# A change to a kernel

A Trainium2 kernel in raw Bass. Each change is traced through the code before it is run; then its result is given, and at the end why.

## The inputs

From the reference program:

~~~python
kernel_name = 'mk_prb_d4_jaxref_r8_e63c30'
~~~

The reference program's inputs, by name, type and shape:

~~~text
L0_attn_x: float32 [4, 1024, 128]
L0_attn_W: float32 [128, 128]
L0_attn_bias: float32 [128]
L0_ffn_W_r: float32 [128, 128]
L0_ffn_W_k: float32 [128, 128]
L0_ffn_W_v: float32 [128, 128]
L0_ffn_mu_r: float32 [128]
L0_ffn_mu_k: float32 [128]
L1_attn_qkv: float32 [128, 3, 16, 64]
L1_attn_out_w: float32 [16, 64, 128]
L1_attn_rpe_bias: float32 [16, 256]
L1_ffn_gate_w: float32 [128, 8]
L1_ffn_gate_b: float32 [8]
L1_ffn_w1: float32 [8, 128, 512]
L1_ffn_b1: float32 [8, 512]
L1_ffn_w2: float32 [8, 512, 128]
L1_ffn_b2: float32 [8, 128]
L1_ffn_ln_g: float32 [128]
L1_ffn_ln_b: float32 [128]
L2_attn_Wq: float32 [128, 128]
L2_attn_Wk: float32 [128, 128]
L2_attn_Wv: float32 [128, 128]
L2_attn_Wo: float32 [128, 128]
L2_ffn_router_w: float32 [128, 8]
L2_ffn_router_b: float32 [8]
L2_ffn_w1: float32 [8, 128, 512]
L2_ffn_b1: float32 [8, 512]
L2_ffn_w2: float32 [8, 512, 128]
L2_ffn_b2: float32 [8, 128]
L2_ffn_ow1: float32 [128, 512]
L2_ffn_ob1: float32 [512]
L2_ffn_ow2: float32 [512, 128]
L2_ffn_ob2: float32 [128]
L3_attn_conv_w: float32 [128, 1, 3]
L3_attn_maa_x: float32 [128]
L3_attn_maa_w: float32 [128]
L3_attn_maa_k: float32 [128]
L3_attn_maa_v: float32 [128]
L3_attn_maa_r: float32 [128]
L3_attn_maa_g: float32 [128]
L3_attn_maa_w1: float32 [128, 160]
L3_attn_maa_w2: float32 [5, 32, 128]
L3_attn_time_decay: float32 [128]
L3_attn_decay_w1: float32 [128, 64]
L3_attn_decay_w2: float32 [64, 128]
L3_attn_Wr: float32 [128, 128]
L3_attn_Wk: float32 [128, 128]
L3_attn_Wv: float32 [128, 128]
L3_attn_Wg: float32 [128, 128]
L3_attn_Wo: float32 [128, 128]
L3_attn_ln_w: float32 [128]
L3_attn_ln_b: float32 [128]
L3_attn_gate_w: float32 [128, 128]
L3_attn_gate_b: float32 [128]
L3_ffn_W_r: float32 [128, 128]
L3_ffn_W_k: float32 [128, 128]
L3_ffn_W_v: float32 [128, 128]
L3_ffn_mu_r: float32 [128]
L3_ffn_mu_k: float32 [128]
~~~

## The kernel

This version passes the check below. Parts that the changes do not touch are left out, as marked.

~~~python
import concourse.bass as bass
from concourse import mybir
from contextlib import ExitStack
import numpy as np
F32 = mybir.dt.float32
BF16 = mybir.dt.bfloat16
U32 = mybir.dt.uint32
I32 = mybir.dt.int32
ALU = mybir.AluOpType
ACT = mybir.ActivationFunctionType
AX = mybir.AxisListType
P = 128
B, T = 4, 1024
# ... lines 14 to 16 left out
CH = 512
# ... lines 18 to 23 left out
    def sb(self, name, shape, dt=F32):
        return self.ctx.enter_context(self.nc.sbuf_tensor(f"{self.tag}_{name}", shape, dt))
    def ps(self, name, shape=(P, CH), dt=F32):
        return self.ctx.enter_context(self.nc.psum_tensor(f"{self.tag}_{name}", list(shape), dt))
    def sem(self, name):
        s = self.nc.alloc_semaphore(f"{self.tag}_{name}")
        self.sems.append(s)
        return s
# ... lines 32 to 35 left out
def load_columns(sp, sem, dst, src, lo=0, hi=None):
    hi = hi or src.shape[1]
    cuts = list(range(lo, hi, 2048)) + [hi]
# ... lines 39 to 42 left out
    ph = Phase(nc, "init")
    loaded, made = ph.sem("loaded"), ph.sem("made")
    small_in, blank, scanned, filled, cut = (ph.sem(n) for n in ("smallin", "blank", "scanned", "filled", "cut"))
# ... lines 46 to 107 left out
    ph = Phase(nc, tag)
    X, XNT = G["X"], G["XNT"]
    stats = ph.sb("stats", [P, NT, 6])
    mean, half, sq, m2, var, sd, rstd = (ph.sb(n, [P, NT]) for n in ("mean", "half", "sq", "m2", "var", "sd", "rstd"))
# ... lines 112 to 146 left out
            def scaled(h):
                dve.wait_ge(rstd_done, h + 1)
                for c in range(h * H // CT, (h + 1) * H // CT):
                    for n in range(c * CT, (c + 1) * CT):
                        ins = scale(dve, n)
                    ins.then_inc(xn_dve, 1)
# ... lines 153 to 186 left out
    ph = Phase(nc, tag)
# ... lines 188 to 190 left out
    dx, xr, xk, sig, kr, k2, prod, delta = (ph.sb(n, [P, 2, CH]) for n in ("dx", "xr", "xk", "sig", "kr", "k2", "prod", "delta"))
# ... lines 192 to 199 left out
    dx_done, mixed, rk_done, sig_done, relu_done, k2_done, v_done, prod_done, delta_done, tr_done, x_done, wc_psum, wc_done = (
        ph.sem(n) for n in names)
# ... lines 202 to 206 left out
            def mix(c):
                s = c % 2
                dve.tensor_tensor(dx[:, s, :], tokens(c, 1), tokens(c, 0), ALU.subtract).then_inc(dx_done, 1)
                if c >= 2:
                    dve.wait_ge(rk_done, c - 1)
                dve.wait_ge(dx_done, c + 1)
                dve.scalar_tensor_tensor(xr[:, s, :], dx[:, s, :], mu_r, tokens(c, 0), ALU.mult, ALU.add)
                dve.scalar_tensor_tensor(xk[:, s, :], dx[:, s, :], mu_k, tokens(c, 0), ALU.mult, ALU.add).then_inc(mixed, 1)
# ... lines 215 to 227 left out
            def add(c):
                dve.wait_ge(tr_done, c + 1)
                rows = X[:, c * CT:(c + 1) * CT, :]
                dve.tensor_tensor(rows, rows, pst[c % NV][:, :].rearrange("p (k d) -> p k d", k=CT), ALU.add).then_inc(x_done, 1)
# ... lines 232 to 300 left out
def attention(nc, G, tag, wq_all, wk_all, wv_all, wo_all, tab, scale, w1, w2, trips, sp_extra, pool_extra, join=None):
    ph = Phase(nc, tag)
# ... lines 303 to 330 left out
    pA, pC = ([ph.ps(f"{n}{h}") for h in range(2)] for n in "AC")
    pair = ph.ps("B", (P, HG, CH))
# ... lines 333 to 336 left out
    pP = ph.ps("P")
# ... lines 338 to 341 left out
    t_ps, t_sb_a, t_sb_d, pv_ps, o_sb, y_ps, x_sb = (
        ph.sem(n) for n in ("tps", "tsba", "tsbd", "pvps", "osb", "yps", "xsb"))
# ... lines 344 to 717 left out
            def add(bank, p, j, hook):
                if p < 0:
                    return
                if join:
                    join["settled"](dve, hook)
                dve.wait_ge(y_ps, p * 2 + j + 1)
                b = p % B
                xv = groups(X[:, b * TT:(b + 1) * TT, :].rearrange("p (g k) d -> p g (k d)", g=4), j)
                dve.tensor_tensor(xv, xv, bank[:, :].rearrange("p (g t) -> p g t", g=2), ALU.add).then_inc(x_sb, 1)
# ... lines 727 to 765 left out
    ph = Phase(nc, "a2")
# ... lines 767 to 772 left out
    NS = 3
    mix = G["XR"][:, :, :].rearrange("p a b -> p (a b)").rearrange("p (i t c) -> p i t c", i=IT, t=TT)
# ... lines 775 to 809 left out
    e_ps, e_sb, weighed, o_sb, r_inv = (ph.sem(n) for n in ("eps", "esb", "weighed", "osb", "rinvs"))
# ... lines 811 to 814 left out
        half, first_n, without = (0, 0, OUT1) if n < MAXIMA else (1, MAXIMA, OUT0)
# ... lines 816 to 831 left out
    ring = {}
    def take(*use):
        ring[use] = len(ring)
    def take_pair(it, pair):
        for half in range(2):
# ... lines 837 to 1090 left out
    ph = Phase(nc, "a2o")
    X = G["X"]
    mix = G["XR"][:, :, :].rearrange("p a b -> p (a b)").rearrange("p (i t c) -> p i t c", i=4 * B, t=TT)
    rows = ph.sb("rows", [P, 2, CT, 4, 32])
    mT = ph.sb("mT", [P, 2, CH])
    pT = [ph.ps(f"T{i}") for i in range(2)]
    pY = [ph.ps(f"Y{i}") for i in range(2)]
    r_sb, t_ps, t_sb, y_ps, y_sb = (ph.sem(n) for n in ("rsb", "tps", "tsb", "yps", "ysb"))
# ... lines 1099 to 1146 left out
    ph = Phase(nc, "f1r")
    XNT, XR = G["XNT"], G["XR"]
    E, W, TL = 8, R["width"], R["tiles"]
# ... lines 1150 to 1152 left out
    io, lgt, mx, both, cum, tot, run, pos = (ph.sb(n, wide) for n in ("io", "lgt", "mx", "both", "cum", "tot", "run", "pos"))
# ... lines 1154 to 1160 left out
    count, first = ph.sb("count", [P, E]), ph.sb("first", [P, E])
# ... lines 1162 to 1165 left out
    pL, pC, pD, pE = (ph.ps(n) for n in ("L", "C", "D", "E"))
    const, own, bias_sb, bias_ps, lg_ps, both_sb, cnt_ps, dif_sb, ex_sb = (
        ph.sem(n) for n in ("const", "own", "biassb", "biasps", "lgps", "bothsb", "cntps", "difsb", "exsb"))
    ends_sb, ends_ps, past_sb, eid_ps, rows_out = (
        ph.sem(n) for n in ("endssb", "endsps", "pastsb", "eidps", "rowsout"))
# ... lines 1171 to 1275 left out
    ph = Phase(nc, "f1t")
    FC, NW = 4, 3
    W, TL = R["width"], R["tiles"]
# ... lines 1279 to 1288 left out
    pY = [ph.ps(f"Y{i}", (P, P)) for i in range(2)]
# ... lines 1290 to 1292 left out
    w_ok, b_ok, x_ps, x_sb, up, gelu, down, sum_sb, y_sb, spread_ps, spread_sb = (
        ph.sem(n) for n in ("wok", "bok", "xps", "xsb", "up", "gelu", "down", "sumsb", "ysb", "spreadps", "spreadsb"))
# ... lines 1295 to 1396 left out
def routing(nc, G, layer):
    W, TL = P + 1, 2 * NT + 8
    def sb(name, shape, dt):
        return layer.enter_context(nc.sbuf_tensor("f1" + name, shape, dt))
# ... lines 1401 to 1403 left out
    R["rows"] = nc.dram_tensor("f1_rows", [N, P], F32).ap()
# ... lines 1405 to 1407 left out
    R["ring_in"] = [nc.alloc_semaphore(f"f1_ringin{n}") for n in range(3)]
    R["sent"] = [nc.alloc_semaphore(f"f1_sent{n}") for n in range(3)]
    return R
def dispatch(R):
    ring, ring_in, sent = R["ring"], R["ring_in"], R["sent"]
# ... lines 1413 to 1425 left out
def collect(G, R, wts, join):
    def fetch(sp):
        G["in2_n"] = load_columns(sp, G["in2"], G["WB"], wts[1])
        join["load"](sp)
    def gather(pool, k):
        c, t = divmod(k, NT)
        place = bass.IndirectOffsetOnAxis(ap=R["slot"][:, c, t:t + 1], axis=0)
        if c == 0:
            pool.indirect_dma_start(out=R["acc"][:, t, :], out_offset=None, in_=R["outs"][:, :], in_offset=place)\
                .then_inc(R["gathered"], 16)
        else:
            if t == 0:
                pool.wait_ge(R["gathered"], 16 * NT)
            pool.indirect_dma_start(out=R["acc"][:, t, :], out_offset=None, in_=R["outs"][:, :], in_offset=place,
                                    compute_op=ALU.add).then_inc(R["joined"], 16)
    return fetch, gather
def moe_join(nc, G, rows, R, free):
# ... lines 1443 to 1450 left out
    mean, half, sq, m2, var, sd, rstd, shift = (carve(NT) for _ in range(8))
# ... lines 1452 to 1464 left out
    def vector(dve, step, x_sb, outputs):
# ... lines 1466 to 1491 left out
        if 0 <= pair < PAIRS and part == 2:
            xv = X[:, 2 * pair:2 * pair + 2, :]
# ... lines 1494 to 1517 left out
def front(nc, G, rw, rb, w1, b1, w2, b2, ow1, ob1, ow2, rows, buf, ybuf, wq, wk, wv, V9, qstack, kstack, scale, R):
    ph = Phase(nc, "f2")
    X, XNT, XR = G["X"], G["XNT"], G["XR"]
    E, FC, CAP = 8, 4, 160
    SL = E * CAP
    ST = SL // P
# ... lines 1524 to 1542 left out
        ph.sb(n, [P, NT]) for n in ("eid", "rank", "valid", "inval", "spare", "slot", "scf", "gaf", "tmp"))
# ... lines 1544 to 1547 left out
    pY = [ph.ps(f"Y{i}") for i in range(2)]
# ... lines 1549 to 1552 left out
        ph.sem(n) for n in ("biassb", "biasps", "lgps", "own", "onehot", "cntps", "slots"))
    o_up, o_relu, o_down, o_sum, o_add = (ph.sem(n) for n in ("oup", "orelu", "odown", "osum", "oadd"))
    v_ps, v_sb, j_ps, j_high, j_rest, j_mid, j_low = (
        ph.sem(n) for n in ("vps", "vsb", "jps", "jhigh", "jrest", "jmid", "jlow"))
    parts_out = [ph.sem(f"partsout{n}") for n in range(NP)]
    bt_ps, bt_sb, up, act_up, dve_up, down, act_down, yt_ps, yt_sb = (
        ph.sem(n) for n in ("btps", "btsb", "up", "actup", "dveup", "down", "actdown", "ytps", "ytsb"))
    SR = qstack.shape[1]
# ... lines 1561 to 1563 left out
    groups = [list(range(k, min(k + CT, ST))) for k in range(0, ST, CT)]
# ... lines 1565 to 1568 left out
    with nc.Block() as block:
        @block.sync
        def _(sp):
# ... lines 1572 to 1576 left out
            for j in range(1, JOBS, 2):
                b, s, _, place = job(j)
                stack = (qstack, kstack)[s]
                for a in range(3):
                    sp.wait_ge((j_high, j_mid, j_low)[a], j + 1)
                    for n, pair in enumerate(PAIRS):
                        if pair[s] == a:
                            dst = bass.AP(stack.tensor, (b * 16 * SR + n * 8) * T, [[SR * T, 16], [T, 8], [1, T]])
# ... lines 1585 to 1610 left out
        def _(pe):
# ... lines 1612 to 1702 left out
            def turn(n):
                group = groups[n]
# ... lines 1705 to 1725 left out
        def _(act):
# ... lines 1727 to 1738 left out
            def high(j):
                b, s, half, place = job(j)
# ... lines 1741 to 1743 left out
                act.activation(parts[:, place, 0, half * CH:(half + 1) * CH], pS[j % 2][:, :], ACT.Copy,
                               scale=(scale, 1.0)[s]).then_inc(j_high, 1)
# ... lines 1746 to 1770 left out
        def _(dve):
# ... lines 1772 to 1789 left out
            def split(j):
                b, s, half, place = job(j)
                cols = slice(half * CH, (half + 1) * CH)
# ... lines 1793 to 1871 left out
def wkv(nc, G, tag, w, mixer, spare, out):
    ph = Phase(nc, tag)
    X, XNT = G["X"], G["XNT"]
    HK = 8
    GN_EPS = 1e-5 * 64
    NS = B * HK
    spare = list(spare)
    def tile(name, pair=False):
# ... lines 1880 to 1892 stand in the diff
    pC = [ph.ps(f"C{i}") for i in range(2)]
    mw_r, mw_k, mw_v, mu_r, mu_k = mixer
    EARLY = 4
    SLOT = (0, 1, 2, 0, 0, 1, 2, 0)
    LAST_IN = (None, None, None, 0, 3, 1, 2, 4)
# ... lines 1898 to 1904 stand in the diff
        ph.sem(n) for n in ("ldx", "lmixed", "lrk", "lrelu", "lk2", "lsig", "lv", "ldelta", "ltr", "lx"))
    stored = ph.sem("stored")
    rows_out = out.rearrange("(n p) d -> p n d", p=P)
    consts, ca_sb, x5_sb, dec_sb, xv_sb, rs_sb, g1_sb, g2_sb, gn_sb, yg_sb = (
        ph.sem(n) for n in ("consts", "casb", "x5sb", "decsb", "xvsb", "rssb", "g1sb", "g2sb", "gnsb", "ygsb"))
    dx1, dx2, xv1, ln_sb, de_sb, yc_sb = (ph.sem(n) for n in ("dx1", "dx2", "xv1", "lnsb", "desb", "ycsb"))
    v_ps, kv_ps, scanned, sum_sb, sr_sb, y_ps, c_ps = (
        ph.sem(n) for n in ("vps", "kvps", "scanned", "sumsb", "srsb", "yps", "cps"))
    KINDS = ("t5a", "t5b", "gate", "m_w", "m_k", "d1", "m_v", "d2", "m_r", "k", "m_g", "r", "g", "cen", "var", "out")
# ... lines 1914 to 1934 stand in the diff
        return XNT[:, b, by + h * CH:by + (h + 1) * CH]
    with nc.Block() as block:
        @block.sync
        def _(sp):
            def store(c, n):
                sp.dma_start(rows_out[:, c * CT:(c + n) * CT, :], X[:, c * CT:(c + n) * CT, :]).then_inc(stored, 16)
            sp.wait_ge(l_x, EARLY)
            for b in range(2):
                sp.wait_ge(emptied["out"], 2 * b + 2)
# ... lines 1944 to 1949 left out
            sp.wait_ge(emptied["out"], 7)
            sp.wait_ge(l_x, 7)
            store(6, 1)
            sp.wait_ge(emptied["out"], 8)
            sp.wait_ge(l_x, 8)
            store(7, 1)
# ... lines 1956 to 2008 stand in the diff
                elif kind == "var":
                    pe.wait_ge(emptied["cen"], count)
                    ins = pe.matmul(out[:, :], w["mean8"], sq[:, cut], start=True, stop=True)
                else:
                    pe.wait_ge(gn_sb, b + 1)
                    for t in range(CT):
# ... lines 2015 to 2020 stand in the diff
                    pe.wait_ge(xv_sb, 2 * b + 2)
                if n >= 2:
                    pe.wait_ge(scanned, n - 1)
                else:
                    pe.wait_ge(l_x, EARLY)
                for cut in cuts:
                    ins = pe.matmul(pV[n % 2][:, cut], w["Wv8"][:, v * P:(v + 1) * P], xv[b % 2][:, cut], start=True, stop=True)
# ... lines 2028 to 2046 stand in the diff
                if LAST_IN[c] is not None:
                    pe.wait_ge(l_x, LAST_IN[c] + 1)
                if c >= EARLY:
                    pe.wait_ge(scanned, NS)
# ... lines 2051 to 2056 left out
            def turn(c):
                s = SLOT[c]
                pe.wait_ge(l_delta, c + 1)
                for t in range(CT):
# ... lines 2061 to 2090 stand in the diff
                for v in range(HK):
# ... lines 2092 to 2109 stand in the diff
            turn(4)
# ... lines 2111 to 2117 stand in the diff
        @block.scalar
# ... lines 2119 to 2137 stand in the diff
                        ins = act.copy(k[s][:, cut], src[:, :])
                    elif kind == "r":
                        ins = act.copy(r[s][:, cut], src[:, :])
                    elif kind == "g":
                        ins = act.activation(g[s][:, cut], src[:, :], ACT.Silu)
                    elif kind == "cen":
                        act.copy(yc[:, cut], src[:, :]).then_inc(yc_sb, 1)
                        ins = act.activation(sq[:, cut], src[:, :], ACT.Square)
                    else:
                        ins = act.activation(rs[:, cut], src[:, :], ACT.Ln, bias=eps[:, 0:1])
                    ins.then_inc(emptied[kind], 1)
            def decay(b):
                act.wait_ge(emptied["d2"], 2 * b + 2)
                act.activation(dec[b % 2][:, :], dec[b % 2][:, :], ACT.Exp, scale=-1.0).then_inc(dec_sb, 1)
            def deviation(b):
                act.wait_ge(emptied["var"], 2 * b + 2)
                act.activation(rs[:, :], rs[:, :], ACT.Exp, scale=-0.5).then_inc(rs_sb, 1)
            def shape(b):
                act.wait_ge(g1_sb, b + 1)
                act.activation(sq[:, :], yc[:, :], ACT.Identity, bias=w["ln_b"], scale=w["ln_w"]).then_inc(g2_sb, 1)
            def chunk(c):
                s = SLOT[c]
                act.wait_ge(l_rk, c + 1)
                if c == EARLY:
                    act.wait_ge(sum_sb, NS)
                act.activation(mkr[s], low[s], ACT.Relu).then_inc(l_relu, 1)
# ... lines 2164 to 2170 stand in the diff
            chunk(0)
            evacuate("t5a", 0)
            evacuate("t5b", 0)
            chunk(1)
            evacuate("gate", 0)
            chunk(2)
            evacuate("d1", 0)
# ... lines 2178 to 2206 stand in the diff
            evacuate("var", B - 1)
            deviation(B - 1)
# ... lines 2209 to 2212 left out
        def _(dve):
            def begin(b):
# ... lines 2215 to 2241 stand in the diff
                dve.wait_ge(rs_sb, b + 1)
                dve.wait_ge(yc_sb, 2 * b + 2)
                dve.tensor_tensor(yc[:, :], yc[:, :], rs[:, :], ALU.mult).then_inc(g1_sb, 1)
            def final(b):
                dve.wait_ge(g2_sb, b + 1)
                dve.wait_ge(emptied["g"], 2 * b + 2)
                dve.tensor_tensor(yg[:, :], sq[:, :], g[b % 2][:, :], ALU.mult).then_inc(gn_sb, 1)
# ... lines 2249 to 2256 left out
            dve.tensor_scalar(less[:, :], w["conv_w"][:, 1:2], -1.0, None, ALU.add).then_inc(consts, 1)
# ... lines 2258 to 2265 left out
            def weighed(c):
                s = SLOT[c]
                dve.wait_ge(l_v, c + 1)
                dve.wait_ge(l_sig, c + 1)
                if LAST_IN[c] is not None:
                    dve.wait_ge(l_tr, LAST_IN[c] + 1)
                dve.tensor_tensor(mdelta[s], msig[s], low[s], ALU.mult).then_inc(l_delta, 1)
            def collect(c):
                rows = X[:, c * CT:(c + 1) * CT, :]
                dve.wait_ge(l_tr, c + 1)
                if c == EARLY:
                    dve.wait_ge(emptied["out"], 2 * B - 2)
                dve.tensor_tensor(rows, rows, high[SLOT[c]].rearrange("p (k d) -> p k d", k=CT), ALU.add).then_inc(l_x, 1)
            dve.wait_ge(consts, 3)
            interpolate(0)
# ... lines 2281 to 2299 stand in the diff
                for v in range(HK):
                    n, s = b * HK + v, v % 2
                    dve.wait_ge(v_ps, n + 1)
                    if v == 0:
# ... lines 2304 to 2327 stand in the diff
            interpolate(5)
            interpolate(6)
            weighed(4)
            interpolate(7)
            collect(4)
            weighed(5)
# ... lines 2334 to 2344 left out
def pack(inputs):
    a = {k: np.asarray(v) for k, v in inputs.items()}
    cols, at = [[], [], []], {}
    def put(name, m, part=0):
        m = np.asarray(m)
        if m.shape[0] < P:
            m = np.concatenate([m, np.zeros((P - m.shape[0], m.shape[1]), m.dtype)], 0)
        at[name] = (part, sum(c.shape[1] for c in cols[part]), m.shape[1])
        cols[part].append(m)
# ... lines 2354 to 2373 left out
    put("rb", a["L2_ffn_router_b"].reshape(8, 1), 1)
    put("x1", a["L2_ffn_w1"].transpose(1, 0, 2).reshape(P, 4096), 1)
    put("xb1", a["L2_ffn_b1"].reshape(32, P).T, 1)
    put("x2", a["L2_ffn_w2"].reshape(32, P, P).transpose(1, 0, 2).reshape(P, 4096), 1)
    put("xb2", a["L2_ffn_b2"].T, 1)
    put("ow1", a["L2_ffn_ow1"], 1)
# ... lines 2380 to 2398 stand in the diff
    with ExitStack() as ctx:
        def sb(name, shape, dt=F32):
            return ctx.enter_context(nc.sbuf_tensor(name, shape, dt))
# ... lines 2402 to 2407 left out
        def w(name, rows=P):
            part, lo, n = at[name]
            return (G["WA"], G["WB"], G["WA"])[part][0:rows, lo:lo + n]
        tab1 = nc.dram_tensor("tab1", [16, P - 1 + T], F32).ap()
        qstack = nc.dram_tensor("qstack", [B * 16, 54, T], BF16).ap()
        kstack = nc.dram_tensor("kstack", [B * 16, 54, T], BF16).ap()
# ... lines 2414 to 2434 left out
        if "2" in stages:
            buf = nc.dram_tensor("slots", [8 * 160 + N, P], F32).ap()
            ybuf = nc.dram_tensor("slot_out", [8 * 160 + 1, P], F32).ap()
            with nc.sbuf_tensor("V9", [P, 4 * B, 4, TT, 9], F32) as V9, nc.sbuf_tensor("f2place", [P, NT], U32) as place:
# ... lines 2439 to 2445 left out
        layernorm(nc, G, "n3", lambda sp: sp.wait_ge(in3, load_columns(sp, in3, G["WA"], wts[2])))
        if "3" in stages:
# ... lines 2448 to 2454 stand in the diff
            spare += [rows[:, lo:lo + T] for lo in range(0, NT * P, T)]
            wkv(nc, G, "a3", aw, tuple(w("L3" + n) for n in ("W_r", "W_k", "W_v", "mu_r", "mu_k")), spare, out)
# ... lines 2457 to 2468 left out
~~~

## The check

Each version is built for the chip and then run in the instruction-level simulator with its race detector on. The run must end, and the outputs must be finite and agree with the reference within bounds. A version can fail by a data race, a semaphore race, a deadlock, NaN or inf, wrong values, a read of memory that it has not written, or a refusal by the build. The simulator fills memory that was never written with NaN and refuses most reads of bytes that still belong to an earlier tile.

## Change 1, to the kernel above

~~~diff
--- before.py
+++ after.py
@@ -1880,13 +1880,14 @@
         if pair:
             return [tile(f"{name}{i}") for i in range(2)]
         return spare.pop() if spare else ph.sb(name, [P, T])
-    r, k, dec, g, gate, xv = (tile(n, True) for n in ("r", "k", "dec", "g", "gate", "xv"))
-    ca, dx, x5, t5a, xw, xk, xr, xg = (tile(n) for n in ("ca", "dx", "x5", "t5a", "xw", "xk", "xr", "xg"))
+    r, k, dec, g, gate, xv, dx = (tile(n, True) for n in ("r", "k", "dec", "g", "gate", "xv", "dx"))
+    ca, x5, t5a, xw, xk, xr, xg = (tile(n) for n in ("ca", "x5", "t5a", "xw", "xk", "xr", "xg"))
     yg, yc, sq, rs = (tile(n) for n in ("yg", "yc", "sq", "rs"))
-    Sf, Sr = (tile(n, True) for n in ("Sf", "Sr"))
-    Ss = tile("Ss")
+    Sf = tile("Sf", True)
+    NR = 4
+    Sr = [tile(f"Sr{i}") for i in range(NR)]
     Sb = ph.sb("Sb", [P, 2, T + 1])
-    t5b, td = ph.sb("t5b", [32, T]), ph.sb("td", [64, T])
+    t5b, td = ph.sb("t5b", [64, CH]), ph.sb("td", [P, CH])
     eps, centre, less = ph.sb("geps", [P, 1]), ph.sb("centre", [P, P]), ph.sb("less", [P, 1])
     pV = kv = [ph.ps(f"V{i}", (P, T)) for i in range(2)]
     pY = ph.ps("Y", (P, T))
@@ -1898,7 +1899,7 @@
     mdx, mxr, mxk = (ph.sb(n, [P, 3, CH]) for n in ("mdx", "mxr", "mxk"))
     mkr = [Sf[0][:, 0:CH], Sf[0][:, CH:T], Sf[1][:, 0:CH]]
     mdelta = [Sr[0][:, 0:CH], Sr[0][:, CH:T], Sr[1][:, 0:CH]]
-    msig = [Sf[1][:, CH:T], Sr[1][:, CH:T], Ss[:, 0:CH]]
+    msig = [Sf[1][:, CH:T], Sr[1][:, CH:T], Sr[2][:, 0:CH]]
     low = [t[:, 0:CH] for t in (*pV, pY)]
     high = [t[:, CH:T] for t in (*pV, pY)]
     l_dx, l_mixed, l_rk, l_relu, l_k2, l_sig, l_v, l_delta, l_tr, l_x = (
@@ -1914,21 +1915,29 @@
     emptied = {kind: ph.sem("e" + kind.replace("_", "")) for kind in KINDS}
     cuts = (slice(0, CH), slice(CH, T))
     mixed = dict(w=xw, k=xk, r=xr, g=xg)
-    FIRST = ("t5a", "t5b", "gate", "m_w", "m_k", "d1", "m_v", "d2", "m_r", "k", "m_g", "r", "g")
-    NEXT = {0: ("t5a", "t5b", "gate"), 1: ("m_w",), 2: ("d1", "m_k"), 3: ("d2", "m_v"), 4: ("k", "m_r"), 5: ("r", "m_g"), 6: ("g",)}
-    LAST = {0: ("cen",), 1: ("var",), 6: ("out",)}
+    NEXT = {0: ((("t5a", 0),), (("t5a", 1),), (("t5b", 0),)),
+            1: ((("gate", 0),), (("gate", 1),), (("m_w", 0), ("m_v", 0))),
+            2: ((("m_w", 1), ("m_v", 1)),),
+            3: ((("d1", 0),), (("m_k", 0), ("m_r", 0))),
+            4: ((("d2", 0), ("d2", 1)), (("m_k", 1), ("m_r", 1))),
+            5: ((("k", 0),), (("k", 1),), (("m_g", 0), ("m_g", 1))),
+            6: ((("r", 0),), (("r", 1),)),
+            7: ((("g", 0),), (("g", 1),))}
+    LAST = {2: ((("cen", 0),), (("cen", 1),)), 3: ((("var", 0),), (("var", 1),)), 7: ((("out", 0),), (("out", 1),))}
     def products(b, v):
-        after = [(kind, b + 1) for kind in NEXT.get(v, ()) if b + 1 < B]
-        front = [(kind, b - 1) for kind in LAST.get(v, ()) if b]
-        return after + front if v == 6 else front + after
-    ring = [(kind, 0, h) for kind in FIRST for h in range(2)]
+        after = [tuple((kind, b + 1, h) for kind, h in group) for group in NEXT[v]] if b + 1 < B else []
+        front = [tuple((kind, b - 1, h) for kind, h in group) for group in LAST.get(v, ())] if b else []
+        return after + front if v == 7 else front + after
+    ring = [(kind, 0, h) for v in range(HK) for group in NEXT[v] for kind, h in group]
     for b in range(B):
         for v in range(HK):
-            ring += [(kind, c, h) for kind, c in products(b, v) for h in range(2)]
+            ring += [key for group in products(b, v) for key in group]
     ring += [(kind, B - 1, h) for kind in ("cen", "var", "out") for h in range(2)]
     place = {key: n for n, key in enumerate(ring)}
     def bank(kind, b, h):
         return pC[place[kind, b, h] % 2]
+    def count_of(kind, b, h):
+        return b + 1 if kind in ("t5b", "d1") else 2 * b + h + 1
     def tokens(c, by):
         return XNT[:, c // 2, by + c % 2 * CH:by + (c % 2 + 1) * CH]
     def shifted(b, h, by):
@@ -1956,53 +1965,97 @@
             sp.wait_ge(stored, 16 * 6)
         @block.gpsimd
         def _(pool):
+            def conv(b, h):
+                cut, n = cuts[h], 2 * b + h + 1
+                pool.wait_ge(ca_sb, n)
+                if b >= 2:
+                    pool.wait_ge(emptied["m_g"], 2 * b - 2)
+                    pool.wait_ge(emptied["gate"], 2 * b - 2)
+                pool.scalar_tensor_tensor(dx[b % 2][:, cut], shifted(b, h, 1), less[:, 0:1], ca[:, cut], ALU.mult,
+                                          ALU.add).then_inc(dx1, 1)
+                pool.wait_ge(dx1, n)
+                pool.scalar_tensor_tensor(dx[b % 2][:, cut], shifted(b, h, 2), w["conv_w"][:, 2:3], dx[b % 2][:, cut],
+                                          ALU.mult, ALU.add).then_inc(dx2, 1)
+            def begin(b):
+                pool.wait_ge(emptied["t5a"], 2 * b)
+                pool.wait_ge(emptied["t5b"], b)
+                for h in range(2):
+                    cut, n = cuts[h], 2 * b + h + 1
+                    pool.wait_ge(dx2, n)
+                    pool.scalar_tensor_tensor(x5[:, cut], dx[b % 2][:, cut], w["maa_x"], shifted(b, h, 1), ALU.mult,
+                                              ALU.add).then_inc(x5_sb, 1)
+            def add_x(b):
+                for h in range(2):
+                    cut, n = cuts[h], 2 * b + h + 1
+                    pool.wait_ge(emptied["m_v"], n)
+                    pool.tensor_tensor(xv[b % 2][:, cut], xv[b % 2][:, cut], shifted(b, h, 1), ALU.add).then_inc(xv_sb, 1)
+            def scaled(b):
+                pool.wait_ge(rs_sb, b + 1)
+                pool.wait_ge(yc_sb, 2 * b + 2)
+                pool.tensor_tensor(yc[:, :], yc[:, :], rs[:, :], ALU.mult).then_inc(g1_sb, 1)
+            def final(b):
+                pool.wait_ge(g2_sb, b + 1)
+                pool.wait_ge(emptied["g"], 2 * b + 2)
+                pool.tensor_tensor(yg[:, :], sq[:, :], g[b % 2][:, :], ALU.mult).then_inc(gn_sb, 1)
             pool.memset(eps[:, :], GN_EPS)
             pool.memset(Sb[:, :, T:T + 1], 0.0).then_inc(consts, 1)
+            pool.wait_ge(l_mixed, EARLY)
+            conv(1, 0)
+            conv(1, 1)
+            begin(1)
             for b in range(B):
                 for v in range(HK):
-                    n, s = b * HK + v, v % 2
+                    n, s, q = b * HK + v, v % 2, v % NR
                     if v == 0:
                         pool.wait_ge(emptied["r"], 2 * b + 2)
-                    if n >= 2:
-                        pool.wait_ge(y_ps, n - 1)
+                    if n >= NR:
+                        pool.wait_ge(y_ps, (n - NR) // 2 + 1)
                     pool.wait_ge(scanned, n + 1)
-                    if n:
-                        pool.wait_ge(sr_sb, n)
-                    pool.tensor_tensor(Ss[:, :], Sf[s][:, :], Sb[:, s, 1:T + 1], ALU.add).then_inc(sum_sb, 1)
+                    pool.tensor_tensor(Sr[q][:, :], Sf[s][:, :], Sb[:, s, 1:T + 1], ALU.add).then_inc(sum_sb, 1)
                     pool.wait_ge(sum_sb, n + 1)
-                    pool.tensor_tensor(Sr[s][:, :], Ss[:, :], r[b % 2][:, :], ALU.mult).then_inc(sr_sb, 1)
+                    pool.tensor_tensor(Sr[q][:, :], Sr[q][:, :], r[b % 2][:, :], ALU.mult).then_inc(sr_sb, 1)
+                    if v in (0, 1) and b + 2 < B:
+                        conv(b + 2, v)
+                    if v == 2 and b + 1 < B:
+                        add_x(b + 1)
+                    if v == 3 and b:
+                        scaled(b - 1)
+                    if v == 4 and b + 2 < B:
+                        begin(b + 2)
+                    if v == 5 and b:
+                        final(b - 1)
         @block.tensor
         def _(pe):
-            def product(kind, b, h):
+            def free(kind, b, h):
                 n = place[kind, b, h]
-                out, cut, count = pC[n % 2], cuts[h], 2 * b + h + 1
                 if n >= 2:
                     before = ring[n - 2]
-                    pe.wait_ge(emptied[before[0]], 2 * before[1] + before[2] + 1)
-                if kind in ("t5a", "t5b", "gate"):
+                    pe.wait_ge(emptied[before[0]], count_of(*before))
+            def product(kind, b, h):
+                out, cut, count = bank(kind, b, h), cuts[h], 2 * b + h + 1
+                free(kind, b, h)
+                if kind == "t5a":
                     pe.wait_ge(x5_sb, count)
-                    if kind == "t5a":
-                        ins = pe.matmul(out[:, :], w["maa_w1"][:, 0:P], x5[:, cut], start=True, stop=True)
-                    elif kind == "t5b":
-                        ins = pe.matmul(out[0:32, :], w["maa_w1"][:, P:P + 32], x5[:, cut], start=True, stop=True)
-                    else:
-                        ins = pe.matmul(out[:, :], w["gate_w"], dx[:, cut], start=True, stop=True)
-                elif kind == "m_g":
-                    pe.wait_ge(emptied["t5b"], count)
-                    ins = pe.matmul(out[:, :], w["maa_w2e"], t5b[:, cut], start=True, stop=True)
-                elif kind in ("m_w", "m_k", "m_v", "m_r"):
-                    f = "wkvr".index(kind[2])
-                    pe.wait_ge(emptied["t5a"], count)
-                    ins = pe.matmul(out[:, :], w["maa_w2"][:, f * P:(f + 1) * P], t5a[:, cut], start=True, stop=True)
-                elif kind == "d2":
-                    pe.wait_ge(emptied["d1"], count)
-                    ins = pe.matmul(out[:, :], w["decay_w2"][0:64, :], td[:, cut], start=True, stop=True)
-                elif kind in ("d1", "k", "r", "g"):
-                    name, weights, rows = {"d1": ("w", "decay_w1", 64), "k": ("k", "Wk", P), "r": ("r", "Wr", P),
-                                           "g": ("g", "Wg", P)}[kind]
-                    pe.wait_ge(emptied["m_" + name], count)
-                    pe.matmul(out[0:rows, :], w[weights], shifted(b, h, 1), start=True, stop=False)
-                    ins = pe.matmul(out[0:rows, :], w[weights], mixed[name][:, cut], start=False, stop=True)
+                    ins = pe.matmul(out[:, :], w["maa_w1"][:, 0:P], x5[:, cut], start=True, stop=True)
+                elif kind == "t5b":
+                    pe.wait_ge(x5_sb, 2 * b + 2)
+                    for half in range(2):
+                        ins = pe.matmul(out[32 * half:32 * half + 32, :], w["maa_w1"][:, P:P + 32], x5[:, cuts[half]],
+                                        start=True, stop=True)
+                elif kind == "gate":
+                    pe.wait_ge(dx2, count)
+                    ins = pe.matmul(out[:, :], w["gate_w"], dx[b % 2][:, cut], start=True, stop=True)
+                elif kind == "d1":
+                    pe.wait_ge(emptied["m_w"], 2 * b + 2)
+                    for half in range(2):
+                        pe.matmul(out[64 * half:64 * half + 64, :], w["decay_w1"], shifted(b, half, 1), start=True, stop=False)
+                    for half in range(2):
+                        ins = pe.matmul(out[64 * half:64 * half + 64, :], w["decay_w1"], xw[:, cuts[half]], start=False,
+                                        stop=True)
+                elif kind in ("k", "r", "g"):
+                    pe.wait_ge(emptied["m_" + kind], count)
+                    pe.matmul(out[:, :], w["W" + kind], shifted(b, h, 1), start=True, stop=False)
+                    ins = pe.matmul(out[:, :], w["W" + kind], mixed[kind][:, cut], start=False, stop=True)
                 elif kind == "cen":
                     pe.wait_ge(yg_sb, b + 1)
                     ins = pe.matmul(out[:, :], centre[:, :], yg[:, cut], start=True, stop=True)
@@ -2015,6 +2068,30 @@
                         lo = h * CH + t * P
                         ins = pe.matmul(out[:, t * P:(t + 1) * P], yg[:, lo:lo + P], w["Wo"], start=True, stop=True)
                 ins.then_inc(c_ps, 1)
+            def side_by_side(group):
+                for key in group:
+                    free(*key)
+                for kind, b, h in group:
+                    out, cut = bank(kind, b, h), cuts[h]
+                    if kind == "d2":
+                        pe.wait_ge(emptied["d1"], b + 1)
+                        rows = slice(64 * h, 64 * h + 64)
+                        pe.matmul(out[:, :], w["decay_w2"][rows, :], td[rows, :], start=True, stop=True).then_inc(c_ps, 1)
+                    elif kind == "m_g":
+                        pe.wait_ge(emptied["t5b"], b + 1)
+                        rows = slice(32 * h, 32 * h + 32)
+                        pe.matmul(out[:, :], w["maa_w2e"][rows, :], t5b[rows, :], start=True, stop=True).then_inc(c_ps, 1)
+                    else:
+                        pe.wait_ge(emptied["t5a"], 2 * b + h + 1)
+                        f = "wkvr".index(kind[2])
+                        rows = slice(32 * f, 32 * f + 32)
+                        pe.matmul(out[:, :], w["maa_w2"][rows, :], t5a[rows, cut], start=True, stop=True).then_inc(c_ps, 1)
+            def step(groups):
+                for group in groups:
+                    if len(group) == 1:
+                        product(*group[0])
+                    else:
+                        side_by_side(group)
             def values(n):
                 b, v = divmod(n, HK)
                 if v == 0:
@@ -2028,19 +2105,20 @@
                 ins.then_inc(v_ps, 1)
             def add(n):
                 b, v = divmod(n, HK)
-                pe.wait_ge(sr_sb, n + 1)
+                pe.wait_ge(sr_sb, n + 2)
                 if v == 0:
                     if b:
                         pe.wait_ge(yg_sb, b)
                     else:
                         pe.wait_ge(l_x, 3)
                 for cut in cuts:
-                    ins = pe.matmul(pY[:, cut], w["pick"][:, v * P:(v + 1) * P], Sr[v % 2][:, cut], start=(v == 0),
-                                    stop=(v == HK - 1), skip_group_check=True)
+                    for u in (v, v + 1):
+                        cols, sub = 32 * (u % 2 + 2 * (u // 4)), u // 2 % 2
+                        ins = pe.matmul(pY[cols:cols + 32, cut], w["pick"][:, 32 * sub:32 * sub + 32], Sr[u % NR][:, cut],
+                                        start=(sub == 0), stop=(sub == 1), skip_group_check=True)
                 ins.then_inc(y_ps, 1)
-            def both(kind, b):
-                for h in range(2):
-                    product(kind, b, h)
+            def early(v):
+                step([tuple((kind, 0, h) for kind, h in group) for group in NEXT[v]])
             def first(c):
                 s = SLOT[c]
                 pe.wait_ge(l_mixed, c + 1)
@@ -2061,30 +2139,25 @@
                     ins = pe.transpose(high[s][:, t * P:(t + 1) * P], mdelta[s][:, t * P:(t + 1) * P], G["ident"][:, :])
                 ins.then_inc(l_tr, 1)
             first(0)
-            both("t5a", 0)
+            early(0)
             first(1)
-            both("t5b", 0)
             second(0)
-            both("gate", 0)
-            both("m_w", 0)
+            early(1)
             first(2)
-            both("m_k", 0)
+            early(2)
             turn(0)
             second(1)
-            both("d1", 0)
-            both("m_v", 0)
+            early(3)
             turn(1)
             second(2)
-            both("d2", 0)
+            early(4)
             first(3)
-            both("m_r", 0)
             turn(2)
-            both("k", 0)
+            early(5)
             second(3)
-            both("m_g", 0)
+            early(6)
             turn(3)
-            both("r", 0)
-            both("g", 0)
+            early(7)
             pe.wait_ge(consts, 3)
             values(0)
             for b in range(B):
@@ -2092,18 +2165,16 @@
                     n = b * HK + v
                     if n + 1 < NS:
                         values(n + 1)
-                    if v == 0 and b:
-                        add(n - 1)
-                    for kind, c in products(b, v):
-                        for h in range(2):
-                            product(kind, c, h)
-                    if v:
-                        add(n - 1)
-            add(NS - 1)
-            both("cen", B - 1)
+                    step(products(b, v))
+                    if n and v % 2 == 0:
+                        add(n - 2)
+            add(NS - 2)
+            product("cen", B - 1, 0)
+            product("cen", B - 1, 1)
             first(4)
             first(5)
-            both("var", B - 1)
+            product("var", B - 1, 0)
+            product("var", B - 1, 1)
             second(4)
             first(6)
             second(5)
@@ -2111,7 +2182,8 @@
             first(7)
             second(6)
             turn(5)
-            both("out", B - 1)
+            product("out", B - 1, 0)
+            product("out", B - 1, 1)
             turn(6)
             second(7)
             turn(7)
@@ -2119,19 +2191,21 @@
         def _(act):
             def begin(b):
                 for h in range(2):
+                    if b:
+                        act.wait_ge(dx1, 2 * b - 1 + h)
                     act.activation(ca[:, cuts[h]], shifted(b, h, 0), ACT.Identity, scale=w["conv_w"][:, 0:1]).then_inc(ca_sb, 1)
             def evacuate(kind, b):
-                for h in range(2):
+                for h in range(1 if kind in ("t5b", "d1") else 2):
                     src, cut, s = bank(kind, b, h), cuts[h], b % 2
                     act.wait_ge(c_ps, place[kind, b, h] + 1)
                     if kind == "t5a":
                         ins = act.activation(t5a[:, cut], src[:, :], ACT.Tanh)
                     elif kind == "t5b":
-                        ins = act.activation(t5b[:, cut], src[0:32, :], ACT.Tanh)
+                        ins = act.activation(t5b[:, :], src[0:64, :], ACT.Tanh)
                     elif kind == "gate":
                         ins = act.activation(gate[s][:, cut], src[:, :], ACT.Sigmoid, bias=w["gate_b"])
                     elif kind == "d1":
-                        ins = act.activation(td[:, cut], src[0:64, :], ACT.Tanh)
+                        ins = act.activation(td[:, :], src[:, :], ACT.Tanh)
                     elif kind == "d2":
                         ins = act.activation(dec[s][:, cut], src[:, :], ACT.Exp, bias=w["time_decay"])
                     elif kind == "k":
@@ -2164,7 +2238,7 @@
                 act.wait_ge(l_relu, c + 1)
                 act.activation(mkr[s], mkr[s], ACT.Square).then_inc(l_k2, 1)
                 if c == EARLY + 1:
-                    act.wait_ge(y_ps, NS)
+                    act.wait_ge(y_ps, NS // 2)
                 act.activation(msig[s], high[s], ACT.Sigmoid).then_inc(l_sig, 1)
             act.wait_ge(consts, 3)
             begin(0)
@@ -2178,29 +2252,30 @@
             evacuate("d2", 0)
             decay(0)
             chunk(3)
+            begin(1)
             evacuate("k", 0)
             evacuate("r", 0)
             evacuate("g", 0)
             for b in range(B):
-                if b + 1 < B:
-                    begin(b + 1)
-                if b:
-                    evacuate("cen", b - 1)
+                if b + 2 < B:
+                    begin(b + 2)
                 if b + 1 < B:
                     for kind in ("t5a", "t5b", "gate"):
                         evacuate(kind, b + 1)
                 if b:
+                    evacuate("cen", b - 1)
                     evacuate("var", b - 1)
                     deviation(b - 1)
                 if b + 1 < B:
                     evacuate("d1", b + 1)
+                    evacuate("d2", b + 1)
+                    decay(b + 1)
+                    evacuate("k", b + 1)
                 if b:
                     shape(b - 1)
                 if b + 1 < B:
-                    evacuate("d2", b + 1)
-                    decay(b + 1)
-                    for kind in ("k", "r", "g"):
-                        evacuate(kind, b + 1)
+                    evacuate("r", b + 1)
+                    evacuate("g", b + 1)
             evacuate("cen", B - 1)
             chunk(4)
             chunk(5)
@@ -2215,27 +2290,26 @@
                 for h in range(2):
                     cut, n = cuts[h], 2 * b + h + 1
                     dve.wait_ge(ca_sb, n)
-                    dve.scalar_tensor_tensor(dx[:, cut], shifted(b, h, 1), less[:, 0:1], ca[:, cut], ALU.mult,
+                    dve.scalar_tensor_tensor(dx[0][:, cut], shifted(b, h, 1), less[:, 0:1], ca[:, cut], ALU.mult,
                                              ALU.add).then_inc(dx1, 1)
                     dve.wait_ge(dx1, n)
-                    dve.scalar_tensor_tensor(dx[:, cut], shifted(b, h, 2), w["conv_w"][:, 2:3], dx[:, cut], ALU.mult,
+                    dve.scalar_tensor_tensor(dx[0][:, cut], shifted(b, h, 2), w["conv_w"][:, 2:3], dx[0][:, cut], ALU.mult,
                                              ALU.add).then_inc(dx2, 1)
                     dve.wait_ge(dx2, n)
-                    dve.scalar_tensor_tensor(x5[:, cut], dx[:, cut], w["maa_x"], shifted(b, h, 1), ALU.mult,
+                    dve.scalar_tensor_tensor(x5[:, cut], dx[0][:, cut], w["maa_x"], shifted(b, h, 1), ALU.mult,
                                              ALU.add).then_inc(x5_sb, 1)
-            def mix(name, b):
-                kind = "m_" + name
-                for h in range(2):
-                    cut, n = cuts[h], 2 * b + h + 1
-                    dst = xv[b % 2] if name == "v" else mixed[name]
-                    dve.wait_ge(c_ps, place[kind, b, h] + 1)
-                    dve.scalar_tensor_tensor(dst[:, cut], bank(kind, b, h)[:, :], w["maa_" + name], dx[:, cut], ALU.add,
-                                             ALU.mult).then_inc(emptied[kind], 1)
-                    if name == "v":
-                        dve.wait_ge(emptied[kind], n)
-                        dve.tensor_tensor(dst[:, cut], dst[:, cut], shifted(b, h, 1), ALU.add).then_inc(xv_sb, 1)
+            def mix(name, b, h):
+                kind, cut = "m_" + name, cuts[h]
+                dst = xv[b % 2] if name == "v" else mixed[name]
+                dve.wait_ge(c_ps, place[kind, b, h] + 1)
+                dve.scalar_tensor_tensor(dst[:, cut], bank(kind, b, h)[:, :], w["maa_" + name], dx[b % 2][:, cut], ALU.add,
+                                         ALU.mult).then_inc(emptied[kind], 1)
+            def add_x(b, h):
+                dst, cut = xv[b % 2], cuts[h]
+                dve.wait_ge(emptied["m_v"], 2 * b + h + 1)
+                dve.tensor_tensor(dst[:, cut], dst[:, cut], shifted(b, h, 1), ALU.add).then_inc(xv_sb, 1)
             def gated(b):
-                dve.wait_ge(y_ps, (b + 1) * HK)
+                dve.wait_ge(y_ps, (b + 1) * HK // 2)
                 dve.wait_ge(emptied["gate"], 2 * b + 2)
                 dve.tensor_tensor(yg[:, :], pY[:, :], gate[b % 2][:, :], ALU.mult).then_inc(yg_sb, 1)
             def scaled(b):
@@ -2281,19 +2355,26 @@
             begin(0)
             interpolate(1)
             interpolate(2)
-            mix("w", 0)
+            mix("w", 0, 0)
+            mix("v", 0, 0)
             weighed(0)
-            mix("k", 0)
-            weighed(1)
+            mix("w", 0, 1)
+            mix("v", 0, 1)
             collect(0)
             interpolate(3)
-            mix("v", 0)
+            weighed(1)
+            mix("k", 0, 0)
+            mix("r", 0, 0)
+            add_x(0, 0)
+            add_x(0, 1)
+            collect(1)
             weighed(2)
-            collect(1)
-            mix("r", 0)
+            mix("k", 0, 1)
+            mix("r", 0, 1)
             collect(2)
+            mix("g", 0, 0)
+            mix("g", 0, 1)
             weighed(3)
-            mix("g", 0)
             collect(3)
             dve.wait_ge(l_x, EARLY)
             for b in range(B):
@@ -2304,24 +2385,25 @@
                         dve.wait_ge(emptied["k"], 2 * b + 2)
                         dve.wait_ge(dec_sb, b + 1)
                     dve.tensor_tensor(kv[s][:, :], pV[s][:, :], k[b % 2][:, :], ALU.mult).then_inc(kv_ps, 1)
+                    if b and v == 1:
+                        gated(b - 1)
                     if n >= 2:
                         dve.wait_ge(sum_sb, n - 1)
                     dve.wait_ge(kv_ps, n + 1)
                     dve.tensor_tensor_scan(Sf[s][:, :], dec[b % 2][:, :], kv[s][:, :], 0.0, ALU.mult, ALU.add)
                     dve.tensor_tensor_scan(Sb[:, s, T - 1::-1], kv[s][:, ::-1], dec[b % 2][:, ::-1], 0.0,
                                            ALU.add, ALU.mult).then_inc(scanned, 1)
-                    if v == 0:
-                        if b:
-                            gated(b - 1)
-                        if b + 1 < B:
-                            begin(b + 1)
-                    if b and v == 2:
-                        scaled(b - 1)
-                    if b and v == 3:
-                        final(b - 1)
-                    if 1 <= v <= 5 and b + 1 < B:
-                        mix("wkvrg"[v - 1], b + 1)
-                    if b and v == 6:
+                    if b + 1 < B:
+                        if v in (1, 2):
+                            mix("w", b + 1, v - 1)
+                            mix("v", b + 1, v - 1)
+                        if v in (3, 4):
+                            mix("k", b + 1, v - 3)
+                            mix("r", b + 1, v - 3)
+                        if v == 5:
+                            mix("g", b + 1, 0)
+                            mix("g", b + 1, 1)
+                    if b and v == 7:
                         output(b - 1)
             gated(B - 1)
             interpolate(4)
@@ -2380,19 +2462,28 @@
     put("ob1", a["L2_ffn_ob1"].reshape(4, P).T, 1)
     put("ow2", a["L2_ffn_ow2"].reshape(4, P, P).transpose(1, 0, 2).reshape(P, 512), 1)
     put("Aconv_w", a["L3_attn_conv_w"].reshape(P, 3), 2)
-    for name in ("maa_x", "maa_w", "maa_k", "maa_v", "maa_r", "maa_g", "time_decay", "ln_w", "ln_b", "gate_b"):
+    for name in ("maa_x", "maa_w", "maa_k", "maa_v", "maa_r", "maa_g", "time_decay"):
         put("A" + name, a["L3_attn_" + name].reshape(P, 1), 2)
+    order = [0] * P
+    for h in range(16):
+        for v in range(8):
+            order[32 * (v % 2 + 2 * (v // 4)) + 16 * (v // 2 % 2) + h] = 8 * h + v
+    for name in ("ln_w", "ln_b", "gate_b"):
+        put("A" + name, a["L3_attn_" + name][order].reshape(P, 1), 2)
     put("Amaa_w1", a["L3_attn_maa_w1"], 2)
     w2 = a["L3_attn_maa_w2"]
-    put("Amaa_w2", np.concatenate([np.concatenate([w2[f] if g == f else np.zeros_like(w2[f]) for g in range(4)], 0)
-                                   for f in range(4)], 1), 2)
-    put("Amaa_w2e", w2[4], 2)
-    for name in ("decay_w1", "decay_w2", "Wr", "Wk", "Wg", "Wo", "gate_w"):
+    put("Amaa_w2", w2[0:4].reshape(P, P), 2)
+    put("Amaa_w2e", np.concatenate([w2[4], w2[4]], 0), 2)
+    for name in ("decay_w1", "Wr", "Wk"):
         put("A" + name, a["L3_attn_" + name], 2)
+    put("Adecay_w2", np.concatenate([a["L3_attn_decay_w2"]] * 2, 0), 2)
+    for name in ("Wg", "gate_w"):
+        put("A" + name, a["L3_attn_" + name][:, order], 2)
+    put("AWo", a["L3_attn_Wo"][order], 2)
     put("AWv8", np.repeat(a["L3_attn_Wv"].reshape(P, 16, 8).transpose(0, 2, 1), 8, axis=2).reshape(P, 1024), 2)
-    put("Amean8", np.kron(np.eye(16), np.full((8, 8), 1 / 8)).astype(np.float32), 2)
-    put("Apick", np.concatenate([np.kron(np.eye(16), np.ones((8, 1)) * (np.arange(8) == v)[None]) for v in range(8)],
-                                1).astype(np.float32), 2)
+    put("Amean8", np.kron(np.eye(16), np.full((8, 8), 1 / 8)).astype(np.float32)[order][:, order], 2)
+    heads = np.kron(np.eye(16), np.ones((8, 1))).astype(np.float32)
+    put("Apick", np.concatenate([heads, np.zeros_like(heads), np.zeros_like(heads), heads], 1), 2)
     rows = np.stack([a["L1_ffn_ln_g"], a["L1_ffn_ln_b"], a["L2_ffn_ob2"]])
     return [np.ascontiguousarray(np.concatenate(c, 1)) for c in cols] + [np.ascontiguousarray(rows)], at
 def build(nc, x, wts, rows, out, at, stages="0f1g23h"):
@@ -2448,7 +2539,7 @@
             names = ("conv_w maa_x maa_w maa_k maa_v maa_r maa_g time_decay ln_w ln_b gate_b maa_w1 maa_w2 decay_w1 decay_w2 "
                      "Wr Wk Wg Wo gate_w Wv8 mean8 pick").split()
             aw = {n: w("A" + n) for n in names}
-            aw["maa_w2e"] = w("Amaa_w2e", 32)
+            aw["maa_w2e"] = w("Amaa_w2e", 64)
             free = wts[2].shape[1]
             spare = [G["WA"][:, lo:lo + T] for lo in range(free, G["WA"].shape[1] - T + 1, T)]
             rows = G["XR"][:, :, :].rearrange("p n d -> p (n d)")
~~~

### Trace

1. Hunks in order.
 - Allocation: `dx` becomes a pair, `Ss` goes, `Sr` becomes four tiles, `t5b` is [64, CH], `td` is [P, CH], and `msig[2]` moves to `Sr[2]`.
 - Ring: `NEXT`/`LAST` become groups; t5b and d1 have one entry per b; `count_of` is new.
 - Pool: gains conv, begin, add_x, scaled and final, and the sum is formed in `Sr[q]`.
 - PE: row-tiled `side_by_side`, column-tiled t5b/d1, and `add` takes two v per `y_ps`.
 - ACT: `begin` runs one batch further ahead, and `cen` moves behind t5a, t5b and gate.
 - DVE: mixes go per half, and `gated(b-1)` moves to v == 1 between the product and the scan.
 - pack: `order` permutation, compact maa_w2, and pick of 64 columns.

2. Space. Tiles go from 29 to 31 of 4 KiB; t5b and td give back 4 KiB. The weights lose 384 columns (maa_w2) and 960 (pick). Growth is small. PSUM is pV 4 banks, pY 2, pC 2, which makes 8 as before.

3. Does the permutation hold? u=0,1 go to columns 0, 32 with sub 0; u=2,3 to 0, 32 with sub 1; u=4,5 to 64, 96; u=6,7 to 64, 96 with sub 1. Row 32*(v%2+2*(v//4))+16*(v//2%2)+h carries old channel 8h+v, and `order` says the same. Wg, gate_w, gate_b, ln_w, ln_b, mean8 and Wo are all permuted. `start=(sub == 0)` clears only the quadrant written, by the Trainium skill's PSUM page, so the four groups in a pY bank stay apart. Values are consistent.

4. Are the row tiles legal? m_w/m_v use rows 0:32 and 64:96, m_k/m_r 32:64 and 96:128, d2 0:64 and 64:128. Each pair is adjacent in the ring, so its outputs lie in different pC banks, and `free` waits for both old owners. t5b rows 0:64 come from two 32-row outputs. d1 opens two groups in one bank, in different quadrants, which the same PSUM page calls independent. Closed on hardware grounds.

5. Do dx, x5 and ca survive reuse? conv(2) waits `emptied["m_g"]` >= 2 and `emptied["gate"]` >= 2, the last readers of dx[0]. begin(b) waits t5a >= 2b and t5b >= b before x5 is rewritten. ACT begin(1) waits dx1 >= 1 and 2, begin(2) waits 3 and 4. Increments of dx1 by DVE (first two) and pool are separated by `pool.wait_ge(l_mixed, EARLY)`. Closed.

6. Is there a cycle? For b = 0: ACT begin(1) follows chunk(3) and feeds conv(1); begin(1) on pool then feeds t5a(1). PE n=1 does values(2) on scanned >= 1, gates, then m_w0/m_v0; DVE v=1 empties them; v=2 the second halves; v=3 d1 then m_k0/m_r0; v=4 d2 is emptied by ACT; v=5 k, then m_g. For b = 1, pool `scaled(0)` at v=3 needs var from PE v=3, and `final(0)` at v=5 needs shape after k(2) from PE v=5; neither needs a later pool sum. The last pair is add(30) with sr_sb >= 32. No cycle appears.

7. Sr ring: n=4 waits y_ps >= 1, n=6 waits y_ps >= 2, i.e. the pair that read the slot. ACT's `y_ps, NS // 2` = 16 is the final total. Fine.

8. Does every double buffer that ACT refills still wait for its reader? dec: evacuating d2(b+1) follows the emptying of m_k(b+1) by DVE, after all scans of b-1. k: likewise. r: PE's add(8b-2) waited sr_sb >= 8b before r(b+1). These close.

9. gate remains. Writer: `act.activation(gate[s][:, cut], src[:, :], ACT.Sigmoid, bias=w["gate_b"])` with s = (b+1) % 2. Reader: gated(b-1), `dve.tensor_tensor(yg[:, :], pY[:, :], gate[b % 2][:, :], ...)`. At loop b = 1 the writer handles gate(2) into gate[0], and gated(0) reads gate[0]. Is the read ordered before the write?

10. ACT side at b = 1: begin(3) waits dx1 >= 5, 6 (pool conv(2)); evacuate t5a(2), t5b(2), gate(2) wait only on c_ps. In the old order `evacuate("cen", b - 1)` came first; cen(0) needs `yg_sb` >= 1, which gated(0) increments, so the old order carried the edge. The new order places cen after gate, and the edge is gone from ACT.

11. PE side: gate(2, 0) is in products(1, 1), at n = 9. Before it, values(10) waits `scanned` >= 9, which is the scan of n = 8. DVE runs gated(0) at n = 9 after the kv product, so scanned = 9 is incremented before gated(0) is issued. `free` waits on t5a(2,1) and t5b(2), both ACT. `pe.wait_ge(dx2, 5)` and 6 are met by pool conv(2), run in loop b = 0. add(6) at n = 8 increments y_ps to 4, which only enables gated(0). The first PE wait on yg_sb is in products(1, 2), for cen(0), or add(8) at n = 10. Both come after the gate matmuls.

12. So after scanned = 9 DVE does kv(9) and gated(0) while PE does values(10), gate(2,0), gate(2,1), and ACT writes gate[0]. No semaphore links the read to the write. At b = 2 the same holds for gate(3) in gate[1] against gated(1).

13. Other WAR pairs: yg is protected since output(b-1) on DVE follows gn_sb and c_ps; sq and rs are protected through yg_sb and g1_sb; xv through v_ps. Only gate is open.

14. Weighing: legality of the new tiled matmuls and of pool's scalar_tensor_tensor is a smaller risk of refusal. The missing order on gate exists on every schedule, independent of timing, and a race detector should report ACT's write of gate[0] against DVE's read. The forecast is a data race.

Verdict before the run: it fails with a data race (chance of passing: 8 in 100).

### Result

The version was refused by the build.

~~~text
ValueError: I-34496: Engine Pool is invalid for TensorScalarPtr instruction. Must be DVE. A scalar_tensor_tensor runs only on the Vector engine (DVE), and the compiler refuses the program. Use nc.vector.scalar_tensor_tensor
  line 2547, in build: wkv(nc, G, "a3", aw, tuple(w("L3" + n) for n in ("W_r", "W_k", "W_v", "mu_r", "mu_k")), spare, out)
  line 1966, in wkv: @block.gpsimd
  line 2003, in _: conv(1, 0)
  line 1974, in conv: pool.scalar_tensor_tensor(dx[b % 2][:, cut], shifted(b, h, 1), less[:, 0:1], ca[:, cut], ALU.mult,
~~~

## Trying a fix

The build refuses the first `pool.scalar_tensor_tensor`: `conv(1, 0)` at line 2003 reaches line 1974 inside the `@block.gpsimd` of line 1966, and the message allows that instruction only on DVE. The change moved `conv` and `begin` to Pool, where all three such calls are illegal. DVE must issue them, keeping the waits for `dx`, `ca` and `x5`; Pool keeps its legal `tensor_tensor` work. Two races hide behind this. As steps 9 to 12 say, `gate(b)` overwrites the operand of `gated(b - 2)`. Likewise `g(b)` overwrites what Pool's `final(b - 2)` reads: `add` at v == 6 waits only for `sr_sb` of v == 5, which precedes `final`, and the `gn_sb` wait of `out` follows the g products. ACT needs `yg_sb` and `gn_sb` at `b - 1`.

~~~diff
--- before.py
+++ after.py
@@ -1966,23 +1966,4 @@
         @block.gpsimd
         def _(pool):
-            def conv(b, h):
-                cut, n = cuts[h], 2 * b + h + 1
-                pool.wait_ge(ca_sb, n)
-                if b >= 2:
-                    pool.wait_ge(emptied["m_g"], 2 * b - 2)
-                    pool.wait_ge(emptied["gate"], 2 * b - 2)
-                pool.scalar_tensor_tensor(dx[b % 2][:, cut], shifted(b, h, 1), less[:, 0:1], ca[:, cut], ALU.mult,
-                                          ALU.add).then_inc(dx1, 1)
-                pool.wait_ge(dx1, n)
-                pool.scalar_tensor_tensor(dx[b % 2][:, cut], shifted(b, h, 2), w["conv_w"][:, 2:3], dx[b % 2][:, cut],
-                                          ALU.mult, ALU.add).then_inc(dx2, 1)
-            def begin(b):
-                pool.wait_ge(emptied["t5a"], 2 * b)
-                pool.wait_ge(emptied["t5b"], b)
-                for h in range(2):
-                    cut, n = cuts[h], 2 * b + h + 1
-                    pool.wait_ge(dx2, n)
-                    pool.scalar_tensor_tensor(x5[:, cut], dx[b % 2][:, cut], w["maa_x"], shifted(b, h, 1), ALU.mult,
-                                              ALU.add).then_inc(x5_sb, 1)
             def add_x(b):
                 for h in range(2):
@@ -2000,8 +1981,4 @@
             pool.memset(eps[:, :], GN_EPS)
             pool.memset(Sb[:, :, T:T + 1], 0.0).then_inc(consts, 1)
-            pool.wait_ge(l_mixed, EARLY)
-            conv(1, 0)
-            conv(1, 1)
-            begin(1)
             for b in range(B):
                 for v in range(HK):
@@ -2015,12 +1992,8 @@
                     pool.wait_ge(sum_sb, n + 1)
                     pool.tensor_tensor(Sr[q][:, :], Sr[q][:, :], r[b % 2][:, :], ALU.mult).then_inc(sr_sb, 1)
-                    if v in (0, 1) and b + 2 < B:
-                        conv(b + 2, v)
                     if v == 2 and b + 1 < B:
                         add_x(b + 1)
                     if v == 3 and b:
                         scaled(b - 1)
-                    if v == 4 and b + 2 < B:
-                        begin(b + 2)
                     if v == 5 and b:
                         final(b - 1)
@@ -2204,4 +2177,6 @@
                         ins = act.activation(t5b[:, :], src[0:64, :], ACT.Tanh)
                     elif kind == "gate":
+                        if b >= 2:
+                            act.wait_ge(yg_sb, b - 1)
                         ins = act.activation(gate[s][:, cut], src[:, :], ACT.Sigmoid, bias=w["gate_b"])
                     elif kind == "d1":
@@ -2214,4 +2189,6 @@
                         ins = act.copy(r[s][:, cut], src[:, :])
                     elif kind == "g":
+                        if b >= 2:
+                            act.wait_ge(gn_sb, b - 1)
                         ins = act.activation(g[s][:, cut], src[:, :], ACT.Silu)
                     elif kind == "cen":
@@ -2287,15 +2264,23 @@
         @block.vector
         def _(dve):
+            def conv(b, h):
+                cut, n = cuts[h], 2 * b + h + 1
+                dve.wait_ge(ca_sb, n)
+                if b >= 2:
+                    dve.wait_ge(emptied["m_g"], 2 * b - 2)
+                    dve.wait_ge(emptied["gate"], 2 * b - 2)
+                dve.scalar_tensor_tensor(dx[b % 2][:, cut], shifted(b, h, 1), less[:, 0:1], ca[:, cut], ALU.mult,
+                                         ALU.add).then_inc(dx1, 1)
+                dve.wait_ge(dx1, n)
+                dve.scalar_tensor_tensor(dx[b % 2][:, cut], shifted(b, h, 2), w["conv_w"][:, 2:3], dx[b % 2][:, cut],
+                                         ALU.mult, ALU.add).then_inc(dx2, 1)
             def begin(b):
+                if b:
+                    dve.wait_ge(emptied["t5a"], 2 * b)
+                    dve.wait_ge(emptied["t5b"], b)
                 for h in range(2):
                     cut, n = cuts[h], 2 * b + h + 1
-                    dve.wait_ge(ca_sb, n)
-                    dve.scalar_tensor_tensor(dx[0][:, cut], shifted(b, h, 1), less[:, 0:1], ca[:, cut], ALU.mult,
-                                             ALU.add).then_inc(dx1, 1)
-                    dve.wait_ge(dx1, n)
-                    dve.scalar_tensor_tensor(dx[0][:, cut], shifted(b, h, 2), w["conv_w"][:, 2:3], dx[0][:, cut], ALU.mult,
-                                             ALU.add).then_inc(dx2, 1)
                     dve.wait_ge(dx2, n)
-                    dve.scalar_tensor_tensor(x5[:, cut], dx[0][:, cut], w["maa_x"], shifted(b, h, 1), ALU.mult,
+                    dve.scalar_tensor_tensor(x5[:, cut], dx[b % 2][:, cut], w["maa_x"], shifted(b, h, 1), ALU.mult,
                                              ALU.add).then_inc(x5_sb, 1)
             def mix(name, b, h):
@@ -2353,4 +2338,6 @@
             dve.wait_ge(consts, 3)
             interpolate(0)
+            conv(0, 0)
+            conv(0, 1)
             begin(0)
             interpolate(1)
@@ -2378,4 +2365,7 @@
             collect(3)
             dve.wait_ge(l_x, EARLY)
+            conv(1, 0)
+            conv(1, 1)
+            begin(1)
             for b in range(B):
                 for v in range(HK):
@@ -2394,4 +2384,8 @@
                     dve.tensor_tensor_scan(Sb[:, s, T - 1::-1], kv[s][:, ::-1], dec[b % 2][:, ::-1], 0.0,
                                            ALU.add, ALU.mult).then_inc(scanned, 1)
+                    if v in (0, 1) and b + 2 < B:
+                        conv(b + 2, v)
+                    if v == 4 and b + 2 < B:
+                        begin(b + 2)
                     if b + 1 < B:
                         if v in (1, 2):
~~~

All three illegal calls now sit on DVE, and `dx1`, `dx2` and `x5_sb` each have one incrementing engine. ACT's `begin(b + 2)` precedes its new `gate` wait, so `conv(b + 2, 0)` can run before `gated(b - 1)`; `final(b - 1)` needs `shape`, which precedes the g evacuation. No cycle or extra space appears. The main risk is what the refusal hid: row tiles starting at partition 96, the two open d1 groups in one bank, or another race. Chance of passing: 60 in 100.

The patched version passed the check.

The pass confirms that the refusal is gone and that this order of waits runs to the end with correct values; the patched version was not run on a chip. No run tested the `yg_sb` and `gn_sb` waits alone, so neither race is proven by a run. The patch cures the refusal but gives up Pool's share of `conv` and `begin`, and so their overlap with DVE's other work.

## Why change 1 failed

The deciding rule comes from the build's message: which engine accepts an instruction form is fixed when the program is built, so batch indices, semaphore values and schedule play no part. Before the change these multiply-adds were issued on `dve` in `begin`, and Pool held only `memset` and `tensor_tensor` work in the printed lines of `wkv`.

For the two buffers the rule is that a refill needs an order after the last read. Before the change `evacuate("cen", b - 1)` stood ahead of the gate refill on ACT. DVE ran `final` at v == 3, ahead of `mix("g", b + 1)` at v == 5, whose count the g product awaits.

On a chip. The build refuses this version, so no program exists and nothing reaches a chip.

The trace in hindsight. No step tested the engine of the new Pool calls. Step 5 traced the waits around `conv` and closed. Step 14 named "pool's scalar_tensor_tensor" only as a smaller risk and forecast a data race, the wrong kind of failure. The diff moves `dve.scalar_tensor_tensor` calls to `pool`, and every printed call of it in the passing kernel is on `dve`. A build refusal also comes before any race.

The gate race of steps 9 to 12 holds by the printed waits, though no run reported it. The patched version closes it with a wait on `yg_sb`.

Step 13's "Only gate is open" is false: ACT's write of g(2) into `g[0]` has no order after Pool's `final(0)`. The patched version adds `act.wait_ge(gn_sb, b - 1)`. No run reported that race either.

To carry over. When a change moves an instruction to another engine's queue, first check that this engine accepts that instruction form, before any wait is traced. Here Pool's fused `scalar_tensor_tensor` was refused, while the version that issues it on DVE and leaves Pool its `tensor_tensor` work passed.
